# A change to a kernel

A Trainium2 kernel in raw Bass. Each change is traced through the code before it is run; then its result is given, and at the end why.

## The kernel

This version passes the check below. Parts that the changes do not touch are left out, as marked.

~~~python
import numpy as np
from contextlib import ExitStack
import concourse.bass as bass
from concourse import mybir
F32 = mybir.dt.float32
F32R = mybir.dt.float32r
BF16 = mybir.dt.bfloat16
I32 = mybir.dt.int32
ALU = mybir.AluOpType
ACT = mybir.ActivationFunctionType
AX = mybir.AxisListType
ds = bass.ds
TOKENS, D, HID, EXPERTS, HEADS = 3327, 256, 1024, 8, 8
P = 128
DK = D // HEADS
NT = -(-TOKENS // P)
NP = NT * P
KT = D // P
HT = HID // P
LAST = TOKENS - (NT - 1) * P
CHUNK = 256
NCH = NP // CHUNK
HALF = NT // 2
# ... lines 24 to 38 left out
class Count:
# ... lines 40 to 44 left out
    def settle(self, eng):
        eng.wait_ge(self.sem, self.value)
def constants(nc, m, t, s):
    made, loaded = s("made"), s("params_loaded")
# ... lines 49 to 52 left out
    with nc.sbuf_tensor(named("adj_rows"), [P, 2, NP], F32) as adj_rows, \
            nc.sbuf_tensor(named("zeros"), [P, ZERO_COLS], F32) as zeros, \
            nc.sbuf_tensor(named("iota_i"), [P, 64], I32) as iota_i, \
# ... lines 56 to 80 left out
        def _(act):
            for dst, src in ((m.wg0, t["W0"]), (m.wg1, t["W1"]), (m.gate, t["gate"]), (m.router, t["router"]),
                             (m.rows, t["rows"]), (m.cols, t["cols"]), (m.bias8, t["bias8"])):
                act.dma_start(dst[:], src).then_inc(loaded, 16)
# ... lines 85 to 91 left out
            act.wait_ge(loaded, 16 * 7)
            act.wait_ge(zero_done, 16 * len(zero_dmas))
        @block.sync
        def _(sp):
            sp.dma_start(m.x[:], t["x"]).then_inc(x_loaded, 16)
            with sp.Fori(0, NT // 2) as i:
                for k in range(2):
                    sp.wait_ge(rows_summed, i * 2 + k + 1)
                    sp.dma_start(adj_rows[:, k, :], t["adj"][ds(i * 2 * P + k * P, P), :]).then_inc(rows_loaded[k], 16)
            sp.wait_ge(x_loaded, 16)
        @block.vector
        def _(dve):
            dve.sem_inc(rows_summed, 2)
# ... lines 105 to 120 left out
def inverse_roots(nc, m, s):
    guard, rooted = s("guarded"), s("rooted")
    with nc.sbuf_tensor(named("deg_tmp"), [P, 4, NT], F32) as tmp, nc.Block() as block:
# ... lines 124 to 138 left out
def normalise(nc, m, s, src, dst):
    stats, rooted, applied = s("stats"), s("var_rooted"), s("applied")
    with nc.sbuf_tensor(named("bn_st"), [P, NT, 6], F32) as st, nc.sbuf_tensor(named("bn_mv"), [P, NT, 2], F32) as mv, \
            nc.sbuf_tensor(named("bn_rs"), [P, NT], F32) as rs, nc.sbuf_tensor(named("bn_nb"), [P, NT], F32) as nb, \
            nc.sbuf_tensor(named("bn_vr"), [P, NT], F32) as vr, \
# ... lines 144 to 162 left out
        def _(act):
# ... lines 164 to 166 left out
            with act.Fori(NT // 2, NT) as i:
                act.activation(dst[:, ds(i, 1), :], src[:, ds(i, 1), :], ACT.Identity,
                               bias=nb[:, ds(i, 1)], scale=rs[:, ds(i, 1)])
            act.drain()
def transposed_products(nc, m, s, src, products, take_act, take_dve, n_psum, affine=None, tail_sp=None):
    turned, copied, multiplied = s("turned"), s("copied"), s("multiplied")
    act_took, dve_took = s("act_took"), s("dve_took")
    with nc.sbuf_tensor(named("xt"), [P, 2, KT, P], F32) as xt, nc.psum_tensor(named("ps_turn"), [P, 2, 512], F32) as ps_turn, \
            nc.psum_tensor(named("ps_prod"), [P, 2, n_psum, 512], F32) as ps, nc.Block() as block:
        @block.tensor
        def _(pe):
            def turn(k):
                if k >= 2:
                    pe.wait_ge(copied, k - 1)
                for j in range(KT):
                    last = pe.transpose(ps_turn[:, k % 2, j * P:(j + 1) * P], src[:, k, j * P:(j + 1) * P], m.ident[:])
                last.then_inc(turned, 1)
            def multiply(k):
                pe.wait_ge(copied, k + 1)
# ... lines 186 to 195 left out
        def _(act):
            def copy(k):
                act.wait_ge(turned, k + 1)
                if k >= 2:
                    act.wait_ge(multiplied, k - 1)
                for j in range(KT):
                    if affine:
                        last = act.activation(xt[:, k % 2, j, :], ps_turn[:, k % 2, j * P:(j + 1) * P], ACT.Identity,
                                              bias=affine[1][:, j:j + 1], scale=affine[0][:, j:j + 1])
                if not affine:
                    last = act.activation(xt[:, k % 2].rearrange("p j n -> p (j n)"), ps_turn[:, k % 2, 0:D], ACT.Copy)
                last.then_inc(copied, 1)
# ... lines 208 to 224 left out
def graph_layer(nc, m, t, s, w, dis, bias, relu):
    with nc.sbuf_tensor(named("y_hi"), [P, NT, D], F32R) as y_hi, nc.sbuf_tensor(named("y_lo"), [P, NT, D], F32R) as y_lo:
        def products(pe, xt, ps):
            for j in range(KT):
                last = pe.matmul(ps[:, 0, 0:D], xt[:, j, :], w[:, j, :], start=j == 0, stop=j == KT - 1)
            return last
        def take_act(act, k, ps, took):
            act.activation(y_hi[:, k, :], ps[:, 0, 0:D], ACT.Copy, scale=dis[:, k:k + 1]).then_inc(took, 1)
        def take_dve(dve, k, ps, act_took, took):
            dve.wait_ge(act_took, k + 1)
            dve.scalar_tensor_tensor(y_lo[:, k, :], ps[:, 0, 0:D], dis[:, k:k + 1], y_hi[:, k, :].bitcast(F32),
                                     ALU.mult, ALU.subtract).then_inc(took, 1)
        transposed_products(nc, m, s, m.xhat, products, take_act, take_dve, 1)
        loaded = [s("adj_loaded0"), s("adj_loaded1")]
        hi_made, lo_made, used = s("hi_made"), s("lo_made"), s("halves_used")
        summed, taken, chain = s("chunk_summed"), s("chunk_taken"), s("taking")
        with nc.sbuf_tensor(named("adj_raw"), [P, 2, HALF * CHUNK], F32) as raw, \
                nc.sbuf_tensor(named("adj_hi"), [P, 2, HALF, CHUNK], F32R) as hi, \
                nc.sbuf_tensor(named("adj_lo"), [P, 2, HALF, CHUNK], F32R) as lo, \
                nc.sbuf_tensor(named("gnn_tmp"), [P, 2, D], F32) as tmp, \
                nc.psum_tensor(named("ps_gnn"), [P, 2, 512], F32) as ps, nc.Block() as block:
            @block.sync
            def _(sp):
                with sp.Fori(0, NCH) as c:
                    for k in range(2):
                        sp.wait_ge(lo_made, c * 2 + k + 1)
                        sp.dma_start(raw[:, k, :], t["adjT"][ds(c, 1), k].rearrange("a p n -> p (a n)")).then_inc(loaded[k], 16)
            @block.scalar
            def _(act):
                def split_hi(c, k):
                    act.wait_ge(loaded[k], c * 16 + 16)
# ... lines 256 to 259 left out
                    act.activation(hi[:, k].rearrange("p j n -> p (j n)"), raw[:, k, :], ACT.Copy).then_inc(hi_made, 1)
# ... lines 261 to 265 left out
            def _(pe):
                pe.sem_inc(used, 1)
                pe.sem_inc(summed, 2)
                with pe.Fori(0, NCH) as c:
                    for k in range(2):
                        pe.wait_ge(hi_made, c * 2 + k + 1)
                        pe.wait_ge(lo_made, c * 2 + k + 3)
                        for i in range(2):
                            if k == 0:
                                pe.wait_ge(taken, c * 2 + i + 1)
                            for j in range(HALF):
                                rows = slice(i * P, (i + 1) * P)
# ... lines 278 to 281 left out
                                last = pe.matmul(out, lo[:, k, j, rows], y_hi[:, n, :], start=False, stop=n == NT - 1)
                            if k == 1:
                                last.then_inc(summed, 1)
                        if k == 0:
                            last.then_inc(used, 1)
            @block.vector
            def _(dve):
                dve.sem_inc(lo_made, 2)
                dve.sem_inc(taken, 2)
                def split_lo(c, k):
                    dve.wait_ge(hi_made, c * 2 + k + 1)
                    dve.tensor_tensor(lo[:, k].rearrange("p j n -> p (j n)"), raw[:, k, :],
                                      hi[:, k].rearrange("p j n -> p (j n)").bitcast(F32), ALU.subtract).then_inc(lo_made, 1)
                def take(c):
                    for i in range(2):
                        xs = m.x[:, ds(c * 2 + i, 1), :].rearrange("p a d -> p (a d)")
                        dve.wait_ge(summed, c * 2 + i + 3)
                        dve.scalar_tensor_tensor(tmp[:, i, :], ps[:, i, 0:D], dis[:, ds(c * 2 + i, 1)], bias,
                                                 ALU.mult, ALU.add).then_inc(taken, 1)
                        dve.wait_ge(taken, c * 2 + i + 3)
                        if relu:
                            dve.scalar_tensor_tensor(xs, tmp[:, i, :], 0.0, xs, ALU.max, ALU.add).then_inc(chain, 1)
                        else:
                            dve.tensor_tensor(xs, tmp[:, i, :], xs, ALU.add).then_inc(chain, 1)
# ... lines 306 to 313 left out
def mixture_routes(nc, m, s, bias, top, capacity, chunks, slot_sets, weights):
    c_act, c_dve, c_pe = s("route_exp"), s("route_dve"), s("route_sums")
    with ExitStack() as ctx:
        def sb(name, shape, dt=F32):
            return ctx.enter_context(nc.sbuf_tensor(named("rt_" + name), shape, dt))
# ... lines 319 to 327 left out
        ps = ctx.enter_context(nc.psum_tensor(named("ps_rank"), [P, 2, 512], F32))
        block = ctx.enter_context(nc.Block())
        W = NT * EXPERTS
# ... lines 331 to 336 left out
        def _(dve):
# ... lines 338 to 385 left out
            do(dve.tensor_tensor(steps[:], carry[:, NT, :].rearrange("p (e a) -> p e a", a=1).broadcast_to([P, EXPERTS, NCH]),
                                 m.multiples[:].rearrange("p (a n) -> p a n", a=1).broadcast_to([P, EXPERTS, NCH]), ALU.is_gt))
            do(dve.tensor_reduce(full[:], steps[:], AX.X, ALU.add))
            do(dve.memset(ends[:, 0:1], 0.0))
            for e in range(EXPERTS):
                do(dve.tensor_tensor(ends[:, e + 1:e + 2], ends[:, e:e + 1], full[:, e:e + 1], ALU.add))
            do(dve.tensor_tensor(owner[:], ends[:, 1:].rearrange("p (a e) -> p a e", a=1).broadcast_to([P, chunks, EXPERTS]),
                                 m.iota[:, 0:chunks].rearrange("p (n a) -> p n a", a=1).broadcast_to([P, chunks, EXPERTS]), ALU.is_le))
            do(dve.tensor_reduce(owner_f[:], owner[:], AX.X, ALU.add))
            do(dve.tensor_scalar(m.owner[:, 0:chunks], owner_f[:], float(EXPERTS - 1), None, ALU.min))
            do(dve.tensor_scalar(base[:], ends[:, 0:EXPERTS], float(CHUNK), None, ALU.mult))
            do(dve.tensor_tensor(rank[:], rank[:], by_expert(base[:]), ALU.add))
            do(dve.tensor_scalar(fine[:], ok[:], -1.0, 1.0, ALU.mult, ALU.add))
            for n, (hot, (put, get)) in enumerate(zip(rows_of, slot_sets)):
                do(dve.tensor_tensor(key[:], hot[:], rank[:], ALU.mult))
                do(dve.tensor_reduce(best[:], key[:], AX.X, ALU.add))
                do(dve.scalar_tensor_tensor(total[:], m.token_f[:], float(chunks * CHUNK + n * NP), best[:],
                                            ALU.add, ALU.subtract))
                do(dve.tensor_tensor(total[:], total[:], fine[:], ALU.mult))
                do(dve.tensor_tensor(put[:], total[:], best[:], ALU.add))
                do(dve.tensor_scalar(get[:], best[:], float(chunks * CHUNK - 1), None, ALU.min))
# ... lines 407 to 411 left out
        def _(pe):
            for r in range(rounds):
                pe.wait_ge(c_dve, mask_at[r])
                flat = mask[:].rearrange("p t e -> p (t e)")
                pe.matmul(ps[:, 0, 0:W], m.before[:], flat, start=True, stop=True)
                pe.matmul(ps[:, 1, 0:W], m.ones[:], flat, start=True, stop=True).then_inc(c_pe, 1)
def mixture_scatter(nc, m, s, rows, slots, puts):
    sent = s("rows_sent")
    with nc.Block() as block:
        @block.gpsimd
        def _(pool):
            for put in puts:
                for k in range(NT):
                    pool.indirect_dma_start(out=slots, out_offset=bass.IndirectOffsetOnAxis(put[:, k:k + 1], 0),
                                            in_=rows[:, k, :], in_offset=None).then_inc(sent, 16)
# ... lines 427 to 448 stand in the diff
                for k in range(2):
                    n = i * 2 + k
# ... lines 451 to 509 stand in the diff
            pool.sem_inc(res_free, 2)
            with pool.Fori(0, chunks // 2) as i:
                for k in range(2):
                    n = i * 2 + k
                    pool.wait_ge(out_made, n + 3)
                    pool.dma_start(results[ds(i * 2 * CHUNK + k * CHUNK, CHUNK), :].rearrange("(a p) d -> p a d", p=P),
                                   res[:, k]).then_inc(stored[k], 16)
                    pool.wait_ge(stored[k], i * 16 + 16)
                    pool.sem_inc(res_free, 1)
def mixture_gather(nc, m, s, results, gets, weights, x):
    RING = 4
    come = [s(f"row_come{k}") for k in range(RING)]
    added = s("row_added")
    with nc.sbuf_tensor(named("got"), [P, RING, D], F32) as got, nc.Block() as block:
# ... lines 524 to 532 left out
        def _(dve):
            for n, (k, c) in enumerate(jobs):
# ... lines 535 to 537 left out
                dve.scalar_tensor_tensor(x[:, k, :], got[:, n % RING, :], weights[c][:, k:k + 1], x[:, k, :],
                                         ALU.mult, ALU.add).then_inc(added, 1)
            dve.wait_ge(added, len(jobs))
def gate_logits(nc, m, s, src, w):
    def products(pe, xt, ps):
        for j in range(KT):
            last = pe.matmul(ps[:, 0, 0:EXPERTS], xt[:, j, :], w[:, j, :], start=j == 0, stop=j == KT - 1)
        return last
    def take_act(act, k, ps, took):
        act.activation(m.logits[:, k, :], ps[:, 0, 0:EXPERTS], ACT.Copy).then_inc(took, 1)
    def take_dve(dve, k, ps, act_took, took):
        dve.sem_inc(took, 1)
    transposed_products(nc, m, s, src, products, take_act, take_dve, 1)
def mixture(nc, m, t, s, layer, src, gate, bias, capacity, chunks, slots, results, x):
    n_rows = TOP_K if capacity is None else 1
    with ExitStack() as ctx:
        def sb(name, shape, dt=F32):
            return ctx.enter_context(nc.sbuf_tensor(f"mx{layer}_" + name, shape, dt))
        slot_sets = [(sb(f"put{c}", [P, NT], I32), sb(f"get{c}", [P, NT], I32)) for c in range(n_rows)]
        weights = [sb(f"weight{c}", [P, NT]) for c in range(n_rows)]
        gate_logits(nc, m, s, src, gate)
        mixture_routes(nc, m, s, bias, TOP_K, capacity, chunks, slot_sets, weights)
        mixture_scatter(nc, m, s, src, slots, [put for put, _ in slot_sets])
        expert_layers(nc, m, t, s, layer, chunks, slots, results)
        mixture_gather(nc, m, s, results, [get for _, get in slot_sets], weights, x)
def add_rows(nc, m, s, row):
    done = s("row_added_all")
    with nc.Block() as block:
        @block.vector
        def _(dve):
            dve.tensor_tensor(m.x[:], m.x[:], m.rows[:, row:row + 1, :].broadcast_to([P, NT, D]), ALU.add).then_inc(done, 1)
            dve.wait_ge(done, 1)
# ... lines 570 to 576 left out
def project(nc, m, t, s):
    loaded, kept = s("qkv_loaded"), [s("qk_kept0"), s("qk_kept1")]
    G = 2 * HG
    with nc.sbuf_tensor(named("wqk"), [P, 2, KT, D], F32) as wqk, nc.sbuf_tensor(named("wv"), [P, KT, D], F32) as wv, \
            nc.sbuf_tensor(named("qk_hi"), [P, 2, G, P], F32R) as hi, nc.sbuf_tensor(named("qk_lo"), [P, 2, G, P], F32R) as lo:
        with nc.Block() as block:
            @block.sync
            def _(sp):
                sp.dma_start(wqk[:, 0], t["wq"]).then_inc(loaded, 16)
                sp.dma_start(wqk[:, 1], t["wk"]).then_inc(loaded, 16)
                sp.dma_start(wv[:], t["wv"]).then_inc(loaded, 16)
                sp.wait_ge(loaded, 48)
        def products(pe, xt, ps):
            for g in range(G):
                for j in range(KT):
                    pe.matmul(ps[:, 0, g * P:(g + 1) * P], wqk[:, g // HG, j, g % HG * P:(g % HG + 1) * P], xt[:, j, :],
                              start=j == 0, stop=j == KT - 1)
            for j in range(KT):
                last = pe.matmul(ps[:, 1, 0:D], xt[:, j, :], wv[:, j, :], start=j == 0, stop=j == KT - 1)
            return last
        def take_act(act, k, ps, took):
            if k >= 2:
                act.wait_ge(kept[k % 2], k // 2 * 32)
            for g in range(G):
                last = act.activation(hi[:, k % 2, g, :], ps[:, 0, g * P:(g + 1) * P], ACT.Identity,
                                      bias=m.cols[:, 4 + g:5 + g])
            last.then_inc(took, 1)
        def take_dve(dve, k, ps, act_took, took):
            dve.tensor_tensor(m.xhat[:, k, :], ps[:, 1, 0:D], m.rows[:, 4, :], ALU.add)
            dve.wait_ge(act_took, k + 1)
            for g in range(G):
                last = dve.scalar_tensor_tensor(lo[:, k % 2, g, :], ps[:, 0, g * P:(g + 1) * P], m.cols[:, 4 + g:5 + g],
                                                hi[:, k % 2, g, :].bitcast(F32), ALU.add, ALU.subtract)
            last.then_inc(took, 1)
        def store(sp, act_took, dve_took):
            for k in range(NT):
                sp.wait_ge(act_took, k + 1)
                sp.wait_ge(dve_took, k + 1)
                for n, part in enumerate((hi, lo)):
                    sp.dma_start(m.qk[n, :, :, k * P:(k + 1) * P].rearrange("g p n -> p g n"),
                                 part[:, k % 2].bitcast(F32)).then_inc(kept[k % 2], 16)
            for k in range(2):
                sp.wait_ge(kept[k], 16 * NT)
        transposed_products(nc, m, s, m.xhat, products, take_act, take_dve, 2,
                            affine=(m.cols[:, 0:2], m.cols[:, 2:4]), tail_sp=store)
KEYS = 512
STACK = 3 * DK
# ... lines 624 to 636 stand in the diff
    def uses(b, has_next):
        last = finish if not (isinstance(b, int) and b <= 0) else []
        return ahead[:WO_AT] + last + ahead[WO_AT:] if has_next else last
    N_USES = len(ahead) + len(finish)
    PER_HG = len(ahead) * NCH + len(finish) * NCH
    scale = float(DK) ** -0.5
    k_loaded = [s(f"k_loaded{h}") for h in range(FOUR)]
    q_loaded, wo_loaded = [s("q_loaded0"), s("q_loaded1")], s("wo_loaded")
    ones_row = s("ones_row")
    scored, exped, used = s("scored"), s("exped"), s("probs_used")
    x_made, x_free, max_made, rows_made, context = s("x_made"), s("x_free"), s("max_made"), s("rows_made"), s("context")
    pool_added, dve_added, summed = s("pool_added"), s("dve_added"), s("summed")
    with ExitStack() as ctx:
        def sb(name, shape, dt=F32):
            return ctx.enter_context(nc.sbuf_tensor(named("at_" + name), shape, dt))
        def pb(name, shape):
            return ctx.enter_context(nc.psum_tensor("ps_" + name, shape, F32))
        kst, qst = sb("kst", [STACK + 1, FOUR, NP], F32R), sb("qst", [STACK + 1, 2, FOUR, CHUNK], F32R)
        probs, wo = sb("probs", [P, RING, FOUR, CHUNK]), sb("wo", [P, HG, D])
        pool_sum, dve_sum = sb("pool_sum", [P, 2, FOUR, CHUNK]), sb("dve_sum", [P, 2, FOUR, CHUNK])
        part_max, maxima = sb("part_max", [P, QT * FOUR, KC]), sb("maxima", [P, QT * FOUR], BF16)
        rden, cx = sb("rden", [P, CHUNK]), sb("cx", [P, CHUNK])
        ps_s, ps_oz = pb("s", [P, 2, FOUR, CHUNK]), pb("oz", [P, 2, 2, CHUNK])
        ps_x = pb("x", [P, 2, 512])
        block = ctx.enter_context(nc.Block())
        def blocks(eng, one):
            for hg in range(HG):
                one(hg, -1, 1, True)
                one(hg, 0, 0, True)
                with eng.Fori(0, (NCH - 3) // 2) as i:
                    one(hg, i * 2 + 1, 1, True)
                    one(hg, i * 2 + 2, 0, True)
                one(hg, NCH - 2, 1, True)
                one(hg, NCH - 1, 0, False)
# ... lines 671 to 677 left out
        def _(sp):
            sp.dma_start(wo[:], t["wo"]).then_inc(wo_loaded, 16)
            def load_queries(hg, b, par):
                sp.wait_ge(scored, hg * NCH * NT + 2 * NT if isinstance(b, int) else b * NT + (hg * NCH + 1) * NT)
                for r, part in enumerate((0, 1, 0)):
                    sp.dma_start(qst[r * DK:(r + 1) * DK, par, :, :].bitcast(F32),
                                 m.qk[part, hg, :, ds(b * CHUNK, CHUNK)].rearrange("(h p) n -> p h n", p=DK)).then_inc(q_loaded[par], 16)
# ... lines 685 to 693 left out
        def sum_tiles(eng, hg, b, par, k, tiles, total, added):
# ... lines 695 to 698 left out
            eng.wait_ge(exped, g * NT + (k + 3))
            if n == 1:
                eng.wait_ge(summed, g + 1)
                eng.tensor_tensor(total[:, par], probs[:, slot(par, tiles[0])], probs[:, slot(par, k)], ALU.add)\
                   .then_inc(added, 2)
            else:
                eng.wait_ge(added, g * len(tiles) + (n + RING))
                eng.tensor_tensor(total[:, par], total[:, par], probs[:, slot(par, k)], ALU.add).then_inc(added, 1)
        @block.gpsimd
        def _(pool):
            pool.memset(kst[STACK:STACK + 1].bitcast(F32), 1.0).then_inc(ones_row, 1)
            pool.sem_inc(pool_added, RING)
            def one(hg, b, par, has_next):
                if isinstance(b, int) and b < 0:
                    return
                for k in POOL_TILES:
                    sum_tiles(pool, hg, b, par, k, POOL_TILES, pool_sum, pool_added)
            blocks(pool, one)
        @block.tensor
        def _(pe):
            pe.sem_inc(scored, 2 * NT)
            pe.sem_inc(used, RING)
            pe.sem_inc(summed, 2)
            def use_x(hg, b, par, kind, c, u):
                if kind == "max":
                    h, qt, kc = c // (QT * KC), c // KC % QT, c % KC
                    n = min(KEYS, NP - kc * KEYS)
                    if isinstance(b, int) and b < 0 and qt == 0 and kc == 0:
                        pe.wait_ge(k_loaded[h], (hg + 1) * 48)
                    pe.wait_ge(x_free, u + 1)
                    pe.matmul(ps_x[:, c % 2, 0:n], qst[0:STACK, 1 - par, h, qt * P:(qt + 1) * P],
                              kst[0:STACK, h, kc * KEYS:kc * KEYS + n], start=True, stop=True).then_inc(x_made, 1)
                elif kind == "row":
                    if c == 0:
                        pe.wait_ge(max_made, b + (hg * NCH + 2))
                    pe.wait_ge(x_free, u + 1)
                    for hh in range(2):
                        for qt in range(QT):
                            col = (c * 2 + hh) * QT + qt
                            last = pe.matmul(ps_x[STACK:STACK + 1, c, hh * CHUNK + qt * P:hh * CHUNK + (qt + 1) * P],
                                             maxima[:, col:col + 1], m.ident_b[:], start=True, stop=True)
                    last.then_inc(x_made, 1)
                else:
                    if c == 0:
# ... lines 743 to 749 stand in the diff
                    pe.wait_ge(rows_made, g + 1)
# ... lines 751 to 756 stand in the diff
                    last = pe.matmul(ps_oz[h * DK:(h + 1) * DK, par, 1, :], m.ones[0:rows, 0:DK],
                                     source[0:rows, h, :], start=False, stop=stop, skip_group_check=True)
                return last
            direct = [k for k in range(NT) if k not in POOL_TILES and k not in DVE_TILES]
            def values(hg, b, par, k):
                g = b + hg * NCH
                pe.wait_ge(exped, g * NT + (k + 3))
                rows = LAST if k == NT - 1 else P
                for h in range(FOUR):
                    lanes = slice(h * DK, (h + 1) * DK)
                    last = pe.matmul(ps_oz[lanes, par, 0, :], m.xhat[0:rows, k, (hg * FOUR + h) * DK:(hg * FOUR + h + 1) * DK],
                                     probs[0:rows, slot(par, k), h, :], start=k == 0, stop=k == NT - 1,
                                     skip_group_check=True)
                if k in direct:
                    last = sums(par, probs[:, slot(par, k)], rows, False)
                last.then_inc(used, 1)
            def one(hg, b, par, has_next):
                first = isinstance(b, int) and b < 0
                todo = [(kind, c, uses_before(hg, b) + n) for n, (kind, c) in enumerate(uses(b, has_next))]
                if first and hg == 0:
                    pe.wait_ge(ones_row, 1)
                    pe.wait_ge(wo_loaded, 16)
                if has_next:
                    if first:
                        pe.wait_ge(q_loaded[0], 48 * (hg * (NCH // 2 + 1) + 1))
                    elif par == 0:
                        pe.wait_ge(q_loaded[1], b * 24 + 48 * (hg * (NCH // 2) + 1))
                    else:
                        pe.wait_ge(q_loaded[0], b * 24 + (24 + 48 * (hg * (NCH // 2 + 1) + 1)))
                if first:
                    for kind, c, u in todo:
# ... lines 788 to 804 stand in the diff
                pe.wait_ge(pool_added, g * len(POOL_TILES) + (len(POOL_TILES) + RING))
                sums(par, pool_sum[:, par], P, True).then_inc(summed, 1)
                if not has_next:
                    for n in range(QT):
                        use_x(hg, b + 1, par, "out", n, (hg + 1) * PER_HG - QT + n)
            blocks(pe, one)
        @block.scalar
        def _(act):
            act.sem_inc(exped, 2)
            def one(hg, b, par, has_next):
                if isinstance(b, int) and b < 0:
                    if hg:
                        act.wait_ge(used, hg * NCH * NT + RING)
                        act.wait_ge(pool_added, hg * NCH * len(POOL_TILES) + RING)
                        act.wait_ge(dve_added, hg * NCH * len(DVE_TILES) + RING)
                    return
                g = b + hg * NCH
                for k in range(NT):
                    act.wait_ge(scored, g * NT + (k + 1 + 2 * NT))
                    act.wait_ge(used, g * NT + (k + 1))
                    act.wait_ge(pool_added, g * len(POOL_TILES) + (up_to(POOL_TILES, k - RING) + RING))
                    act.wait_ge(dve_added, g * len(DVE_TILES) + (up_to(DVE_TILES, k - RING) + RING))
                    act.activation(probs[:, slot(par, k)], ps_s[:, k % 2], ACT.Exp, scale=scale).then_inc(exped, 1)
            blocks(act, one)
        @block.vector
        def _(dve):
            dve.sem_inc(x_free, 2)
            dve.sem_inc(dve_added, RING)
# ... lines 833 to 838 left out
            def read_x(hg, b, par, kind, c, u):
# ... lines 840 to 847 left out
                elif kind == "row":
                    dve.tensor_scalar(qst[STACK:STACK + 1, 1 - par, c * 2:c * 2 + 2, :].rearrange("p h n -> p (h n)"),
                                      ps_x[STACK:STACK + 1, c, :], -1.0, None, ALU.mult).then_inc(x_free, 1)
                    if c == 1:
                        dve.wait_ge(x_free, u + 3)
                        dve.sem_inc(rows_made, 1)
                else:
                    xs = m.x[:, ds(b * QT + (c - QT), 1), :].rearrange("p a d -> p (a d)")
                    dve.tensor_tensor(xs, ps_x[:, c, 0:D], xs, ALU.add).then_inc(x_free, 1)
            def one(hg, b, par, has_next):
                first = isinstance(b, int) and b < 0
                todo = [(kind, c, uses_before(hg, b) + n) for n, (kind, c) in enumerate(uses(b, has_next))]
                if not first and not (isinstance(b, int) and b == 0):
                    divide(hg, b - 1, 1 - par)
                at = {}
                for n, k in enumerate(DVE_TILES):
                    at.setdefault(min(len(todo), len(todo) * (k + 2) // (NT - 2)), []).append(k)
                for n in range(len(todo) + 1):
                    if not first:
                        for k in at.get(n, []):
                            sum_tiles(dve, hg, b, par, k, DVE_TILES, dve_sum, dve_added)
                    if n < len(todo):
                        read_x(hg, b, par, *todo[n])
                if not has_next:
                    divide(hg, b, par)
                    for n in range(QT):
                        read_x(hg, b + 1, par, "out", n, (hg + 1) * PER_HG - QT + n)
# ... lines 875 to 883 left out
def second_mixture(nc, m, t, s):
    normalise(nc, m, s, m.x, m.xhat)
    scaled, loaded = s("ln2_scaled"), s("x_back")
    with nc.sbuf_tensor(named("x_back"), [P, NT, D], F32) as back, nc.Block() as block:
        @block.sync
        def _(sp):
            sp.dma_start(back[:].rearrange("p t d -> p (t d)"), m.x_kept).then_inc(loaded, 16)
        @block.vector
        def _(dve):
            dve.tensor_tensor(m.xhat[:], m.xhat[:], m.rows[:, 2:3, :].broadcast_to([P, NT, D]), ALU.mult).then_inc(scaled, 1)
            dve.wait_ge(scaled, 1)
            dve.tensor_tensor(m.xhat[:], m.xhat[:], m.rows[:, 3:4, :].broadcast_to([P, NT, D]), ALU.add).then_inc(scaled, 1)
            dve.wait_ge(loaded, 16)
            dve.tensor_tensor(m.x[:], m.x[:], back[:], ALU.add).then_inc(scaled, 1)
            dve.wait_ge(scaled, 3)
    mixture(nc, m, t, s, 1, m.xhat, m.router, m.bias8[:, 1, :], CAPACITY, MOE1_CHUNKS, m.slots1, m.results1, m.x)
class Memory:
    def __init__(self, nc, ctx):
        def sb(name, shape, dt=F32):
            return ctx.enter_context(nc.sbuf_tensor("k_" + name, shape, dt))
# ... lines 904 to 906 left out
        self.ident, self.ident_b = sb("ident", [P, P]), sb("ident_b", [P, P], BF16)
        self.ones, self.before = sb("ones", [P, P]), sb("before", [P, P])
# ... lines 909 to 914 left out
        self.rows, self.cols = sb("rows", [P, N_ROWS, D]), sb("cols", [P, N_COLS])
# ... lines 916 to 969 left out
def host_layout(inputs):
# ... lines 971 to 983 left out
    rows = ("L0_gnn_b", "L1_gnn_b", "L1_ffn_ln2_g", "L1_ffn_ln2_b", "L1_ffn_bv", "L1_ffn_bo")
# ... lines 985 to 1004 left out
~~~

## The check

Each version is built for the chip and then run in the instruction-level simulator with its race detector on. The run must end, and the outputs must be finite and agree with the reference within bounds. A version can fail by a data race, a semaphore race, a deadlock, NaN or inf, wrong values, a read of memory that it has not written, or a refusal by the build. The simulator fills memory that was never written with NaN and refuses most reads of bytes that still belong to an earlier tile.

## Change 1, to the kernel above

~~~diff
--- before.py
+++ after.py
@@ -427,22 +427,33 @@
             pool.wait_ge(sent, 16 * NT * len(puts))
 def expert_layers(nc, m, t, s, layer, chunks, slots, results):
     loaded = [s("expert_loaded0"), s("expert_loaded1")]
-    turned, copied, hidden_ps, hidden = s("ex_turned"), s("ex_copied"), s("ex_hidden_ps"), s("ex_hidden")
+    turned, rows_hi, rows_lo = s("ex_turned"), s("ex_rows_hi"), s("ex_rows_lo")
+    weights_hi, weights_lo = s("ex_weights_hi"), s("ex_weights_lo")
+    hidden_ps, gelu_made, hidden_hi, hidden_lo = s("ex_hidden_ps"), s("ex_gelu"), s("ex_hidden_hi"), s("ex_hidden_lo")
     out_ps, out_made = s("ex_out_ps"), s("ex_out_made")
     stored, res_free = [s("ex_stored0"), s("ex_stored1")], s("ex_res_free")
     w1_d, w2_d, b1_d, b2_d = (t[f"{n}_{layer}"] for n in ("w1", "w2", "b1", "b2"))
     TT = CHUNK // P
+    W = KT * HID
     with ExitStack() as ctx:
         def sb(name, shape, dt=F32):
             return ctx.enter_context(nc.sbuf_tensor(named("ex_" + name), shape, dt))
-        w1, w2 = sb("w1", [P, 2, KT * HID]), sb("w2", [P, 2, HT * D])
+        w, w_hi, w_lo = sb("w", [P, 2, 2, W]), sb("w_hi", [P, 2, 2, W], F32R), sb("w_lo", [P, 2, 2, W], F32R)
         b1, b2 = sb("b1", [P, 2, HT]), sb("b2", [P, 2, D])
-        rows, rows_t = sb("rows", [P, 2, TT, D]), sb("rows_t", [P, KT, CHUNK])
-        hid, res = sb("hid", [P, HT, CHUNK]), sb("res", [P, 2, TT, D])
+        rows = sb("rows", [P, 2, TT, D])
+        rt_hi, rt_lo = sb("rt_hi", [P, KT, CHUNK], F32R), sb("rt_lo", [P, KT, CHUNK], F32R)
+        hid, hid_hi, hid_lo = sb("hid", [P, HT, CHUNK]), sb("hid_hi", [P, HT, CHUNK], F32R), sb("hid_lo", [P, HT, CHUNK], F32R)
+        res = sb("res", [P, 2, TT, D])
         ps_t = ctx.enter_context(nc.psum_tensor(named("ps_ex_t"), [P, KT, 512], F32))
         ps_h = ctx.enter_context(nc.psum_tensor(named("ps_ex_h"), [P, 4, 512], F32))
         ps_o = ctx.enter_context(nc.psum_tensor(named("ps_ex_o"), [P, TT, 512], F32))
         block = ctx.enter_context(nc.Block())
+        def each_chunk(eng, one):
+            with eng.Fori(0, chunks // 2 - 1) as i:
+                one(i * 2, 0, True)
+                one(i * 2 + 1, 1, True)
+            one(chunks - 2, 0, True)
+            one(chunks - 1, 1, False)
         @block.sync
         def _(sp):
             with sp.Fori(0, chunks // 2) as i:
@@ -451,59 +462,91 @@
                     sp.wait_ge(out_made, n + 1)
                     e = sp.value_load(m.owner[0:1, ds(n, 1)], min_val=0, max_val=EXPERTS - 1)
                     sp.dma_start(rows[:, k], slots[ds(i * 2 * CHUNK + k * CHUNK, CHUNK), :].rearrange("(a p) d -> p a d", p=P)).then_inc(loaded[k], 16)
-                    sp.dma_start(w1[:, k, :], w1_d[ds(e, 1)].rearrange("a p n -> (a p) n")).then_inc(loaded[k], 16)
-                    sp.dma_start(b1[:, k, :], b1_d[ds(e, 1)].rearrange("a p n -> (a p) n")).then_inc(loaded[k], 16)
-                    sp.dma_start(b2[:, k, :], b2_d[ds(e, 1)].rearrange("a p n -> (a p) n")).then_inc(loaded[k], 16)
-                    sp.dma_start(w2[:, k, :], w2_d[ds(e, 1)].rearrange("a p n -> (a p) n")).then_inc(loaded[k], 16)
+                    for dst, src in ((w[:, k, 0, :], w1_d), (w[:, k, 1, :], w2_d), (b1[:, k, :], b1_d), (b2[:, k, :], b2_d)):
+                        sp.dma_start(dst, src[ds(e, 1)].rearrange("a p n -> (a p) n")).then_inc(loaded[k], 16)
+        def arrived(eng, n, k):
+            eng.wait_ge(loaded[k], n * 40 + (80 - 40 * k))
         @block.tensor
         def _(pe):
-            with pe.Fori(0, chunks // 2) as i:
-                for k in range(2):
-                    n = i * 2 + k
-                    pe.wait_ge(loaded[k], i * 80 + 80)
-                    pe.wait_ge(copied, n + 1)
-                    for a in range(TT):
-                        for j in range(KT):
-                            last = pe.transpose(ps_t[:, j, a * P:(a + 1) * P], rows[:, k, a, j * P:(j + 1) * P], m.ident[:])
-                    last.then_inc(turned, 1)
-                    pe.wait_ge(copied, n + 2)
+            def turn(n, k):
+                arrived(pe, n, k)
+                for a in range(TT):
+                    for j in range(KT):
+                        last = pe.transpose(ps_t[:, j, a * P:(a + 1) * P], rows[:, k, a, j * P:(j + 1) * P], m.ident[:])
+                last.then_inc(turned, 1)
+            def three(out, hi, lo, by_hi, by_lo, start, stop):
+                pe.matmul(out, hi, by_hi, start=start, stop=False)
+                pe.matmul(out, hi, by_lo, start=False, stop=False)
+                return pe.matmul(out, lo, by_hi, start=False, stop=stop)
+            turn(0, 0)
+            def one(n, k, has_next):
+                pe.wait_ge(rows_lo, n + 1)
+                pe.wait_ge(weights_lo, n * 2 + 1)
+                for h in range(HT):
+                    pe.wait_ge(gelu_made, n * HT + (h + 1))
+                    for j in range(KT):
+                        at = slice(j * HID + h * P, j * HID + (h + 1) * P)
+                        last = three(ps_h[:, h % 4, 0:CHUNK], w_hi[:, k, 0, at], w_lo[:, k, 0, at],
+                                     rt_hi[:, j, :], rt_lo[:, j, :], j == 0, j == KT - 1)
+                    last.then_inc(hidden_ps, 1)
+                if has_next:
+                    turn(n + 1, 1 - k)
+                pe.wait_ge(out_made, n + 2)
+                pe.wait_ge(hidden_lo, n * HT + 2 * HT)
+                pe.wait_ge(weights_lo, n * 2 + 2)
+                for a in range(TT):
                     for h in range(HT):
-                        pe.wait_ge(hidden, n * HT + h + 1)
-                        for j in range(KT):
-                            last = pe.matmul(ps_h[:, h % 4, 0:CHUNK], w1[:, k, j * HID + h * P:j * HID + (h + 1) * P],
-                                             rows_t[:, j, :], start=j == 0, stop=j == KT - 1)
-                        last.then_inc(hidden_ps, 1)
-                    pe.wait_ge(out_made, n + 2)
-                    pe.wait_ge(hidden, n * HT + HT + 4)
-                    for a in range(TT):
-                        for h in range(HT):
-                            last = pe.matmul(ps_o[:, a, 0:D], hid[:, h, a * P:(a + 1) * P],
-                                             w2[:, k, h * D:(h + 1) * D], start=h == 0, stop=h == HT - 1)
-                    last.then_inc(out_ps, 1)
+                        at, rows_at = slice(h * D, (h + 1) * D), slice(a * P, (a + 1) * P)
+                        last = three(ps_o[:, a, 0:D], hid_hi[:, h, rows_at], hid_lo[:, h, rows_at],
+                                     w_hi[:, k, 1, at], w_lo[:, k, 1, at], h == 0, h == HT - 1)
+                last.then_inc(out_ps, 1)
+            each_chunk(pe, one)
         @block.scalar
         def _(act):
-            act.sem_inc(copied, 1)
-            act.sem_inc(hidden, 4)
-            with act.Fori(0, chunks // 2) as i:
-                for k in range(2):
-                    n = i * 2 + k
-                    act.wait_ge(turned, n + 1)
-                    act.activation(rows_t[:], ps_t[:, :, 0:CHUNK], ACT.Copy).then_inc(copied, 1)
-                    act.wait_ge(out_ps, n + 1)
-                    for h in range(HT):
-                        act.wait_ge(hidden_ps, n * HT + h + 1)
-                        act.activation(hid[:, h, :], ps_h[:, h % 4, 0:CHUNK], ACT.Gelu, bias=b1[:, k, h:h + 1]).then_inc(hidden, 1)
+            act.sem_inc(gelu_made, 4)
+            def prepare(n, k):
+                act.wait_ge(turned, n + 1)
+                act.activation(rt_hi[:], ps_t[:, :, 0:CHUNK], ACT.Copy).then_inc(rows_hi, 1)
+                arrived(act, n, k)
+                for layer in range(2):
+                    act.activation(w_hi[:, k, layer, :], w[:, k, layer, :], ACT.Copy).then_inc(weights_hi, 1)
+            prepare(0, 0)
+            def one(n, k, has_next):
+                act.wait_ge(out_ps, n + 1)
+                for h in range(HT):
+                    act.wait_ge(hidden_ps, n * HT + (h + 1))
+                    act.wait_ge(hidden_lo, n * HT + (h + 1))
+                    act.activation(hid[:, h, :], ps_h[:, h % 4, 0:CHUNK], ACT.Gelu, bias=b1[:, k, h:h + 1]).then_inc(gelu_made, 1)
+                    act.wait_ge(gelu_made, n * HT + (h + 5))
+                    act.activation(hid_hi[:, h, :], hid[:, h, :], ACT.Copy).then_inc(hidden_hi, 1)
+                if has_next:
+                    prepare(n + 1, 1 - k)
+            each_chunk(act, one)
         @block.vector
         def _(dve):
             dve.sem_inc(out_ps, 1)
             dve.sem_inc(out_made, 2)
-            with dve.Fori(0, chunks // 2) as i:
-                for k in range(2):
-                    n = i * 2 + k
-                    dve.wait_ge(out_ps, n + 2)
-                    dve.wait_ge(res_free, n + 1)
-                    dve.tensor_tensor(res[:, k], ps_o[:, :, 0:D], b2[:, k, :].rearrange("p (a d) -> p a d", a=1).broadcast_to([P, TT, D]),
-                                      ALU.add).then_inc(out_made, 1)
+            dve.sem_inc(hidden_lo, HT)
+            def prepare(n, k):
+                dve.wait_ge(rows_hi, n + 1)
+                dve.tensor_tensor(rt_lo[:], ps_t[:, :, 0:CHUNK], rt_hi[:].bitcast(F32), ALU.subtract).then_inc(rows_lo, 1)
+                for layer in range(2):
+                    dve.wait_ge(weights_hi, n * 2 + (layer + 1))
+                    dve.tensor_tensor(w_lo[:, k, layer, :], w[:, k, layer, :], w_hi[:, k, layer, :].bitcast(F32),
+                                      ALU.subtract).then_inc(weights_lo, 1)
+            prepare(0, 0)
+            def one(n, k, has_next):
+                dve.wait_ge(out_ps, n + 1)
+                for h in range(HT):
+                    dve.wait_ge(hidden_hi, n * HT + (h + 1))
+                    dve.tensor_tensor(hid_lo[:, h, :], hid[:, h, :], hid_hi[:, h, :].bitcast(F32), ALU.subtract).then_inc(hidden_lo, 1)
+                if has_next:
+                    prepare(n + 1, 1 - k)
+                dve.wait_ge(out_ps, n + 2)
+                dve.wait_ge(res_free, n + 1)
+                dve.tensor_tensor(res[:, k], ps_o[:, :, 0:D], b2[:, k, :].rearrange("p (a d) -> p a d", a=1).broadcast_to([P, TT, D]),
+                                  ALU.add).then_inc(out_made, 1)
+            each_chunk(dve, one)
             dve.wait_ge(out_made, chunks + 2)
         @block.gpsimd
         def _(pool):
@@ -624,13 +667,14 @@
 FOUR = 4
 RING = 4
 POOL_TILES = [k for k in range(NT - 4) if k % 3 != 2]
-DVE_TILES = [k for k in range(NT - 8) if k % 3 == 2]
+DVE_TILES = [k for k in range(NT - 20) if k % 3 == 2]
 def up_to(tiles, k):
     return sum(x <= k for x in tiles) if k >= 0 else -sum(x > NT + k for x in tiles)
 def attend(nc, m, t, s):
     KC = -(-NP // KEYS)
     QT = CHUNK // P
     N_MAX = QT * FOUR * KC
+    SPREAD = 3
     WO_AT = 8
     ahead = [("max", c) for c in range(N_MAX)] + [("row", half) for half in range(2)]
     finish = [("out", a) for a in range(QT)]
@@ -743,7 +787,7 @@
                         pe.wait_ge(context, (b + hg * NCH) * 2)
                     pe.wait_ge(x_free, u + 1)
                     pe.matmul(ps_x[:, c, 0:D], cx[:, c * P:(c + 1) * P], wo[:, hg, :], start=True, stop=True).then_inc(x_made, 1)
-            def scores(hg, b, par, k):
+            def scores(hg, b, par, k, between):
                 g = b + hg * NCH
                 pe.wait_ge(exped, g * NT + (k + 1))
                 if k == 0:
@@ -751,6 +795,8 @@
                 for h in range(FOUR):
                     last = pe.matmul(ps_s[:, k % 2, h, :], kst[:, h, k * P:(k + 1) * P], qst[:, par, h, :],
                                      start=True, stop=True)
+                    if h == 1:
+                        between()
                 last.then_inc(scored, 1)
             def sums(par, source, rows, stop):
                 for h in range(FOUR):
@@ -788,17 +834,19 @@
                         use_x(hg, b, par, kind, c, u)
                     return
                 g = b + hg * NCH
-                done = 0
+                done = [0]
+                def use_up_to(n):
+                    n = min(n, len(todo) - 2) if has_next and n < len(todo) else min(n, len(todo))
+                    while done[0] < n:
+                        use_x(hg, b, par, *todo[done[0]])
+                        done[0] += 1
                 for k in range(NT):
-                    scores(hg, b, par, k)
-                    upto = len(todo) * (k + 1) // (NT - 2) if k < NT - 2 else len(todo)
-                    if has_next and k < NT - 3:
-                        upto = min(upto, len(todo) - 2)
-                    while done < upto:
-                        use_x(hg, b, par, *todo[done])
-                        done += 1
+                    goal = [len(todo) * (SPREAD * k + j + 1) // (SPREAD * (NT - 2)) for j in range(SPREAD)]
+                    scores(hg, b, par, k, lambda: use_up_to(goal[0]))
+                    use_up_to(goal[1])
                     if k:
                         values(hg, b, par, k - 1)
+                    use_up_to(goal[2])
                 values(hg, b, par, NT - 1)
                 pe.wait_ge(dve_added, g * len(DVE_TILES) + (len(DVE_TILES) + RING))
                 sums(par, dve_sum[:, par], P, False)
~~~

### Trace

1. The hunks in order.
 - Semaphores: `copied` and `hidden` go; `rows_hi`, `rows_lo`, `weights_hi`, `weights_lo`, `gelu_made`, `hidden_hi`, `hidden_lo` arrive.
 - Buffers: w1/w2 become `w`, `w_hi`, `w_lo`; `rows_t` and `hid` are split into hi/lo F32R. `each_chunk` peels the last two chunks.
 - Load loop: the same five DMAs per chunk, new destinations. `arrived` is added.
 - PE, ACT and DVE bodies: pipelined, with the next chunk's transposes before the output matmuls.
 - `DVE_TILES` shrinks to k < 6. `SPREAD` is added, `scores` gains `between`, and `use_up_to` replaces the `upto` loop.

2. Space. W is 2048. The three weight buffers take 3*32768 = 98304 bytes per partition. With b1 64, b2 2048, rows 4096, rt 4096, three hid 24576 and res 4096 the sum is 137280. Slot sets and weights add about 624 if TOP_K is 2. `graph_layer` holds y_hi/y_lo 53248, raw/hi/lo 79872 and tmp 2048, or 135168, beside the same resident x and xhat, so the proven peak is exceeded by about 2.7 KB. Against roughly 208 KiB usable (the Trainium skill's SBUF page), 137904 plus 53248 for x and xhat leaves about 21.8 KB. The named residents (rows 6 KB, gate weights about 4 KB, identities and ones under 2 KB) fit there; the omitted members cannot be added. PSUM stays at 2+4+2 = 8 banks.

3. Load counts. `n * 40 + (80 - 40 * k)` gives 80 for n=0,k=0; 80 for n=1,k=1; 160 for n=2,k=0; 160 for n=3,k=1. Each chunk adds 5*16 = 80 to `loaded[k]`, so each wait is for the full total. The next load into a buffer waits `out_made, n + 1`: for n=2 that is 3, the seed 2 plus chunk 0's result. By then chunk 0's transposes, copies, GELUs and subtractions are all upstream of that result. Buffer reuse is ordered.

4. Can `turn(n + 1)` overwrite `ps_t` under a reader? Its readers are ACT's `rt_hi` copy and DVE's `rt_lo` subtraction, and DVE waits `rows_hi, n + 1` first. PE passed `rows_lo, n + 1` at the head of `one(n)`. Both reads are over, and ACT and DVE never read that bank together.

5. Can `prepare(n + 1)` overwrite `rt_hi` while PE still reads it? ACT has waited `hidden_ps` up to n*8+8 inside the h loop, whose increments sit on the last matmuls that use `rt_hi` and `rt_lo`. DVE's old read of `rt_hi` precedes `rows_lo, n + 1`, PE's transposes and `turned, n + 2`. DVE writes `rt_lo` only after `rows_hi, n + 2`, so it inherits the order.

6. Weight buffers. `prepare(n + 1, 1 - k)` overwrites what chunk n-1 used. ACT and DVE both wait `out_ps, n + 1`; with DVE's seed of 1 that means n output stages done, chunks 0 to n-1. `weights_lo, n*2+1` gates layer 1 and `n*2+2` gates layer 2; two increments per chunk match. Each carries the hi copy too, because DVE waits `weights_hi` first.

7. Hidden counts. `gelu_made` starts at 4. For n=0,h=4 PE waits 5, which is GELU 0, freeing bank 0. For n=1,h=0 it waits 9, five GELUs, and chunk 0's h=4 was the last user of bank 0. ACT's own read of `hid` waits `n*HT + (h + 5)`: 5 for the first, exactly its own GELU. `hidden_lo` starts at 8, so n=1,h=0 waits 9, meaning chunk 0's h=0 has been read by DVE. PE waits n*8+16, all eight of chunk n. `hid_hi` and `hid_lo` rewrites sit behind `out_ps, n + 1`. Each new semaphore has a single incrementing engine.

8. Does the pipeline cycle? PE order: hidden(0), turn(1), out(0). DVE order: hid_lo(0), prepare(1), then result(0). DVE's prepare(1) needs ACT's prepare(1), which needs turn(1), which precedes out(0). out(0) needs only `out_made` 2, `hidden_lo` 16 and `weights_lo` 2. In `one(1)`, turn(2) needs load 2, which needs result(0), behind nothing from chunk 1. The last call has no turn and no prepare on all three engines. Chunk parity follows from the old `chunks // 2` loop and its final `chunks + 2` wait.

9. Operands. Both sides of every `three` matmul are F32R tensors written by ACT or DVE. The DVE subtraction of rows has one PSUM input, within the PSUM page's limit. The inner variable `layer` is local to each `prepare`. The omitted lo*lo term is small, as in the graph layer's split; exact bounds are not printed.

10. Attention tiles. NT is 26, so `DVE_TILES` becomes [2, 5]. The branch `n == 1` runs at k=5, adds tiles 2 and 5 and raises `dve_added` by 2; PE waits g*2+6 with seed 4, consistent. ACT's tile 6, reusing tile 2's ring place, waits `up_to` at 2 = 1, which only the add of 2 meets. Tiles 8, 11, 14, 17 move to `direct`, computed from the lists. Their sums use `start=False` after tile 0's value matmul with `start=True` cleared that bank and quadrant, so the first one overwrites and the rest accumulate.

11. Could `between` stall PE on DVE while DVE waits for an unscored tile? With 60 uses, DVE stops before read 17 for tile 5. Inside `scores(2)` the goal is 60*7//72 = 5; inside `scores(5)` it is 60*16//72 = 13. Two-deep `ps_x` needs reads only through 10 for the latter, before DVE's tile-5 stop.

12. The opposite direction: ACT's tile 6 needs the tile-5 add, after reads 0 to 16. PE reaches 17 uses at 3k+j+1=21, k=6,j=2, following `values(5)`, which needs only exped tile 5. PE needs exped tile 6 first at `values(6)` in k=7. No cycle. With 58 uses the stop is before read 16, and 16 uses come at k=6,j=1. In the final block the add of tiles 2 and 5 runs before its reads.

13. Row uses. For k=22 the goals stay at or below 57; at k=23 they give 58, 58 after the cap, then 60. So all uses finish before the block ends. `between` writes only `ps_x`; the outer `last` is reassigned at h=3, so `scored` sits on the final score.

14. Weighing: the riskiest new access is `prepare(n + 1)` rewriting split operands beside PE's output matmuls; `act.wait_ge(out_ps, n + 1)` and the `hidden_ps` waits close it. The space total and tolerance remain residual risks because members and bounds are omitted. The forecast is a pass.

Verdict before the run: it passes the check (chance of passing: 84 in 100).

### Result

The version passed the check.

## Why change 1 passed

A near version read memory that it had not written, or went out of bounds:

~~~text
RuntimeError: Attempt to read data for sbuf tensor at_dve_sum_94 (id: 115) accessed memory that's potentially conflicting with
  - adj_hi_68 (line 242, 
~~~

From that version to this one (the hunks that bear on the fault; 2 others are left out):

~~~diff
--- before.py
+++ after.py
@@ -625,5 +668,5 @@
 RING = 4
 POOL_TILES = [k for k in range(NT - 4) if k % 3 != 2]
-DVE_TILES = [k for k in range(0) if k % 3 == 2]
+DVE_TILES = [k for k in range(NT - 20) if k % 3 == 2]
 def up_to(tiles, k):
     return sum(x <= k for x in tiles) if k >= 0 else -sum(x > NT + k for x in tiles)
~~~

The easiest place to break is the denominator sum in `attend`. `sums(par, dve_sum[:, par], P, False)` runs in every non-priming block, whether or not any tile is assigned to DVE. The code alone sets the rule: in the printed code `dve_sum` is written only by `sum_tiles`, first in the `n == 1` branch `eng.tensor_tensor(total[:, par], probs[:, slot(par, tiles[0])], probs[:, slot(par, k)], ALU.add)`, so the list must reach `n == 1`.

NT is 26. `DVE_TILES = [k for k in range(NT - 20) if k % 3 == 2]` is [2, 5], so the branch writes the sum of both tiles at k=5 and raises `dve_added` by 2. PE waits for g*2+6, seed 4 included, before reading.

In the near version, `range(0)` gives an empty list. PE's wait becomes g*0+4, which `dve.sem_inc(dve_added, RING)` alone meets, and nothing writes `dve_sum`. The message names that pair: a read of `at_dve_sum_94` touched bytes of the earlier `adj_hi_68`.

The expert rewrite also differs between the two versions, to judge by the 43-line offset in the printed hunk's header, but the message does not involve it. That the rewrite is ordered rests on reading its waits and on this clean run. Chip behaviour: not run.

The trace in hindsight. Step 10 decided it: [2, 5] reaches `n == 1`, so `dve_sum` is written before PE's g*2+6 wait is met. How n is formed stands in left-out lines of `sum_tiles`.

Step 8 is false in "result(0), behind nothing from chunk 1": DVE runs `prepare(n + 1, 1 - k)` before the result add, so result(0) follows prepare(1). No cycle arises, since turn(1) precedes out(0) and load 1 needs only the seeded `out_made` 2.

Step 2's "gate weights about 4 KB" is likely mislabelled: `gate` and `router` come to about 64 bytes each, and the 4 KB is `wg0` and `wg1`; shapes are left out. The run settles step 2's space doubt and step 9's tolerance doubt.

To carry over. When a change shortens the list of tiles that feeds an accumulator, check that the list still reaches the branch that first writes it, because a seeded semaphore can let an unconditional reader through with no writer.
